# A change to a kernel

A Trainium2 kernel in raw Bass. Each change is traced through the code before it is run; then its result is given, and at the end why.

## The inputs

The reference program's inputs, by name, type and shape:

~~~text
L0_attn_embeddings: float32 [8, 512, 128]
L0_attn_Wq: float32 [16, 128, 8]
L0_attn_bq: float32 [16, 8]
L0_attn_Wk: float32 [16, 128, 8]
L0_attn_bk: float32 [16, 8]
L0_attn_Wv: float32 [16, 128, 8]
L0_attn_bv: float32 [16, 8]
L0_attn_Wo: float32 [128, 128]
L0_attn_bo: float32 [128]
L0_ffn_gate_w: float32 [8, 128]
L0_ffn_gate_b: float32 [8]
L0_ffn_w1: float32 [8, 128, 176]
L0_ffn_b1: float32 [8, 176]
L0_ffn_w3: float32 [8, 128, 176]
L0_ffn_b3: float32 [8, 176]
L0_ffn_w2: float32 [8, 176, 128]
L0_ffn_b2: float32 [8, 128]
L0_ffn_sw1: float32 [128, 176]
L0_ffn_sb1: float32 [176]
L0_ffn_sw3: float32 [128, 176]
L0_ffn_sb3: float32 [176]
L0_ffn_sw2: float32 [176, 128]
L0_ffn_sb2: float32 [128]
L0_c: float32 [8, 128]
L0_wmod: float32 [128, 768]
L1_attn_W_qkv: float32 [128, 384]
L1_attn_b_qkv: float32 [384]
L1_attn_W_proj: float32 [128, 128]
L1_attn_b_proj: float32 [128]
L1_ffn_W_fc: float32 [512, 128]
L1_ffn_W_proj: float32 [128, 512]
L1_c: float32 [8, 128]
L1_wmod: float32 [128, 768]
~~~

## The kernel

This version passes the check below. Parts that the changes do not touch are left out, as marked.

~~~python
from contextlib import ExitStack
import concourse.bass as bass
from concourse import mybir
F32 = mybir.dt.float32
F32R = mybir.dt.float32r
BF16 = mybir.dt.bfloat16
U32 = mybir.dt.uint32
ALU = mybir.AluOpType
ACT = mybir.ActivationFunctionType
AX = mybir.AxisListType
P = 128
NBATCH, SEQ, D = 8, 512, 128
HEADS, DK = 16, 8
TILES = SEQ // P
GROUP = 4
GROUPS = HEADS // GROUP
# ... lines 17 to 26 left out
CH_SA, CH_CA, CH_GA, CH_SB, CH_CB, CH_GB = range(6)
Q_PARTS = (0, 0, 1, 1, 0, 2)
K_PARTS = (0, 1, 0, 1, 2, 0)
ROWS_H = 64
# ... lines 31 to 33 left out
DENS = 1
VW = 32
def offsets(*widths):
    at, where = 0, {}
    for name, width in widths:
# ... lines 39 to 49 left out
def semaphores(nc, ctx, phase, names):
    return {n: ctx.enter_context(nc.semaphore(f"{phase}_{n}")) for n in names.split()}
def wait_apart(s, eng, sem, value):
    eng.wait_ge(sem, value)
    if not isinstance(value, int):
        eng.sem_inc(s["apart"], 1)
def setup_phase(nc, dram, sb):
    x, ident = sb["x"], sb["ident"]
    with ExitStack() as ctx:
        def tile(name, shape, dt=F32):
            return ctx.enter_context(nc.sbuf_tensor(name, shape, dt))
        cT = tile("cT", [P, 2, NBATCH])
        half = tile("c_tanh", [P, 2, NBATCH])
        sil2 = tile("c_silu2", [P, 2, NBATCH])
        sil = tile("c_silu", [P, 2, NBATCH])
        wmod = tile("wmod", [P, 2, 6 * D])
        gsign = tile("gate_sign", [NBATCH, 4 * P])
# ... lines 67 to 73 stand in the diff
        @block.sync
        def _(sp):
            sp.dma_start(cT[:], dram["c"]).then_inc(s["c"], 16)
# ... lines 77 to 141 stand in the diff
            v.scalar_tensor_tensor(gabs[:], gsign[:], -1.0, src, ALU.add, ALU.mult).then_inc(s["chain"], 1)
            v.wait_ge(s["chain"], 3)
            v.tensor_scalar(gmax[:], gabs[:], GATE_MIN, None, ALU.max).then_inc(s["chain"], 1)
# ... lines 145 to 167 stand in the diff
        sp.wait_ge(s["ctx"], b)
    sp.dma_start(sb["den"][:], sb["Oev"][DENS::VW, :, :]).then_inc(s["compact"], 16)
    sp.dma_start(sb["ctxN"][:], sb["Oev"][0::VW // DK, :, :]).then_inc(s["gath"], 16)
def finish_recip(v, sb, s, b):
    v.wait_ge(s["compact"], 16 * (b + 1))
# ... lines 173 to 175 left out
def finish_spread(sp, sb, s, b):
# ... lines 177 to 181 left out
    for i in range(GROUP):
        sp.dma_start(sb["denB"][DK * GROUPS * i:DK * GROUPS * (i + 1), :],
                     sb["rdram"][GROUPS * i:GROUPS * (i + 1), :].unsqueeze(0).to_broadcast([DK, GROUPS, SEQ]))\
          .then_inc(s["dden"], 16)
def finish_context(v, sb, s, b):
    v.wait_ge(s["gath"], 16 * (b + 1))
    v.wait_ge(s["dden"], 16 * GROUP * (b + 1))
    v.tensor_tensor(sb["ctxT"][:], sb["ctxN"][:], sb["denB"][:], ALU.mult).then_inc(s["ctx"], 1)
def finish_weights(p, sb, s, layer, b):
# ... lines 191 to 193 left out
    p.tensor_tensor(sb["wog"][:], sb[f"wo{layer}"], gate[:, b, :], ALU.mult).then_inc(s["wog"], 1)
    p.tensor_tensor(sb["brow"][:], sb["bop"][:, layer, :], gate[0:1, b, :], ALU.mult).then_inc(s["wog"], 1)
def finish_project(pe, sb, s, b, bank):
    pe.wait_ge(s["ctx"], b + 1)
# ... lines 198 to 203 left out
def finish_add(v, sb, s, b, bank):
    xb = sb["x"][:, b * SEQ:(b + 1) * SEQ]
    v.tensor_tensor(xb, xb, bank, ALU.add).then_inc(s["xup"], 1)
def front_stats(v, sb, s, n):
    if n > 0:
        v.wait_ge(s["norm"], n)
    for t in range(TILES):
        last = v.bn_stats(sb["st"][:, t, :], sb["x"][:, n * SEQ + t * P:n * SEQ + (t + 1) * P])
    last.then_inc(s["veps"], 1)
def front_aggregate(v, sb, s, n):
    v.wait_ge(s["veps"], 3 * n + 1)
    for t in range(TILES):
        last = v.bn_aggr(sb["mv"][:, t, :], sb["st"][:, t, :])
    last.then_inc(s["veps"], 1)
    v.wait_ge(s["veps"], 3 * n + 2)
    v.tensor_scalar(sb["nmean"][:], sb["mv"][:, :, 0], -1.0, None, ALU.mult)
    v.tensor_scalar(sb["ve"][:], sb["mv"][:, :, 1], EPS, None, ALU.add).then_inc(s["veps"], 1)
def front_powers(p, sb, s, n):
    p.wait_ge(s["veps"], 3 * n + 3)
    p.tensor_tensor(sb["rstd"][:], sb["ve"][:], sb["mhalf"][:], ALU.pow).then_inc(s["rstd"], 1)
# ... lines 224 to 226 left out
        last = p.tensor_scalar(sb["xn"][:, t, :], sb["x"][:, n * SEQ + t * P:n * SEQ + (t + 1) * P],
                               sb["nmean"][:, t:t + 1], sb["rstd"][:, t:t + 1], ALU.add, ALU.mult)
    last.then_inc(s["norm"], 1)
def front_transpose(pe, sb, s, n, out):
    pe.wait_ge(s["norm"], n + 1)
    for t in range(TILES):
        last = pe.transpose(out[:, t * P:(t + 1) * P], sb["xn"][:, t, :], sb["ident"][:])
    last.then_inc(s["s_fill"], 1)
def front_project(pe, sb, s, layer, which, out):
    w, hT = sb[f"wqkv{layer}"], sb["hT"]
    if which == "v":
        for t in range(TILES):
            last = pe.matmul(out[:, t * P:(t + 1) * P], hT[:, t * P:(t + 1) * P], w[:, 2 * D:3 * D],
                             start=True, stop=True)
    else:
        last = pe.matmul(out, w[:, 0:D] if which == "q" else w[:, D:2 * D], hT[:], start=True, stop=True)
    last.then_inc(s["s_fill"], 1)
def front_hT(nc, sb, s, layer, n, src):
    nc.scalar.activation(sb["hT"][:], src, ACT.Identity, bias=sb["mods"][:, layer, 0, n:n + 1],
                         scale=sb["mods"][:, layer, 1, n:n + 1]).then_inc(s["s_read"], 1)
def front_qk(nc, sb, s, layer, which, src):
    i = "qk".index(which)
    bias = sb[f"bqk{layer}"][:, i:i + 1]
    nc.scalar.activation(sb["parts"][f"{which}0"][:], src, ACT.Identity, bias=bias)
    nc.scalar.activation(sb["full"][which][:], src, ACT.Identity, bias=bias).then_inc(s["s_read"], 1)
def front_v(nc, sb, s, n, src):
    nc.scalar.activation(sb["VP"][:, n % 2, :, :, 0::VW // DK], src.rearrange("p (t h d) -> p t h d", t=TILES, h=HEADS),
                         ACT.Copy).then_inc(s["s_read"], 1)
def front_split(p, sb, s, which, n):
    full, parts = sb["full"][which], sb["parts"]
    k = 2 * n + (1 if which == "q" else 2)
    p.tensor_tensor(full[:], full[:], parts[f"{which}0"][:], ALU.subtract).then_inc(s["r"], 1)
    p.wait_ge(s["r"], k)
    p.tensor_scalar(parts[f"{which}1"][:], full[:], 1.0, 0.0, ALU.mult, ALU.add).then_inc(s["p1"], 1)
    p.wait_ge(s["p1"], k)
    p.tensor_tensor(parts[f"{which}2"][:], full[:], parts[f"{which}1"][:], ALU.subtract).then_inc(s["p2"], 1)
def front_rows(sp, dram, sb, layer, half, sem):
    for r in range(2):
        sp.dma_start(sb["QP"][6 + r::DK, half], dram[f"spareq{layer}"][r]).then_inc(sem, 16)
        sp.dma_start(sb["KP"][6 + r::DK, half], dram[f"sparek{layer}"][r]).then_inc(sem, 16)
def front_stack(sp, sb, s, which, n, read):
    k = 2 * n + (1 + which)
    for part in range(3):
        if part == 0:
            sp.wait_ge(s["s_read"], read)
        elif part == 1:
            sp.wait_ge(s["p1"], k)
        else:
            sp.wait_ge(s["p2"], k)
        for r in range(6):
            if (Q_PARTS, K_PARTS)[which][r] == part:
                sp.dma_start(sb["QK"[which] + "P"][r::DK, n % 2, :, :], sb["parts"]["qk"[which] + str(part)][:])\
                  .then_inc(s["stacked" + "qk"[which]], 16)
def attention_phase(nc, dram, sb, layer):
    causal = layer == 0
    ph = f"at{layer}"
    VP, Oev = sb["VP"], sb["Oev"]
    QP, KP, idb = sb["QP"], sb["KP"], sb["idb"]
    with ExitStack() as ctx:
        def tile(name, shape, dt=F32):
            return ctx.enter_context(nc.sbuf_tensor(f"{ph}_{name}", shape, dt))
# ... lines 288 to 301 left out
        def bank(name, n=1):
            return ctx.enter_context(nc.psum_tensor(f"{ph}_{name}", [P, n, 512], F32))
# ... lines 304 to 307 left out
        mrow = [s[f"rows{g}"] for g in range(GROUPS)]
        block = ctx.enter_context(nc.Block())
        last_b = NBATCH - 1
        ALLG = NBATCH * GROUPS
        BPG = 6 if causal else 8
        LEAD = 11 if causal else 14
        BPB = BPG * GROUPS
        BEATS = BPB * NBATCH
        SHIFT = 0.0 if causal else ALIBI_SHIFT
        LN_AT, Q_AT, K_AT, V_AT, RECIP_AT, CTX_AT, OUT_AT = (
            (14, 17, 20, 6, 9, 17, 19) if causal else (24, 26, 28, 8, 10, 20, 22))
        CHUNKS = ({5: ((0, 0, 256),), 6: ((0, 256, 512),), 7: ((1, 128, 512),), 8: ((3, 384, 512),), 9: ((2, 256, 512),)}
                  if causal else
                  {6: ((0, 0, 256), (0, 256, 512)), 7: ((1, 0, 256),), 8: ((1, 256, 512),), 9: ((2, 0, 256),),
                   10: ((2, 256, 512),), 11: ((3, 0, 256),), 12: ((3, 256, 512),)})
        NCH = sum(len(c) for c in CHUNKS.values())
# ... lines 324 to 329 stand in the diff
        def slots_S(beat):
            if not 0 <= beat < BEATS:
                return []
            G, t = divmod(beat, BPG)
            if causal and t >= 4:
                return [("exp", G, t, t - 4)]
            return [("exp", G, t, 0), ("exp", G, t, 1)]
        def fills(beat):
            out = []
# ... lines 339 to 346 stand in the diff
            return out
        def chunks(beat):
            return [(beat - off) // BPG for off in CHUNKS if (beat - off) % BPG == 0 and 0 <= (beat - off) // BPG < ALLG], \
                   [off for off in CHUNKS if (beat - off) % BPG == 0 and 0 <= (beat - off) // BPG < ALLG]
# ... lines 351 to 357 left out
        for name in (("ln", 0), ("q", 0), ("k", 0), ("v", 0)):
            s_slot[name] = len(s_slot)
        for beat in range(-LEAD, END):
# ... lines 361 to 370 left out
        def _(pe):
            def open_S(name):
                n = s_slot[name]
                if n >= 3:
                    pe.wait_ge(s["s_read"], n - 2)
# ... lines 376 to 381 left out
            def norm_T(n):
                out = open_S(("ln", n))
                front_transpose(pe, sb, s, n, out)
            def project(which, n):
                out = open_S((which, n))
                pe.wait_ge(s["s_read"], s_slot[("ln", n)] + 1)
                front_project(pe, sb, s, layer, which, out)
            def max_T(G):
                out = open_S(("max", G))
                pe.wait_ge(s["nmx"], G + 1)
                pe.transpose(out[0:32, 0:P // 2].bitcast(BF16), nmx[:, G % 2].rearrange("p a c -> p (a c)"),
                             idb[:]).then_inc(s["s_fill"], 1)
            def max_score(G, t):
                b, g = divmod(G, GROUPS)
                out = open_M(("max", G, t))
                if g == 0 and t == 0:
                    if b == 0:
                        pe.wait_ge(s["const"], 64 if not causal else 96)
                    if b == 1:
                        pe.wait_ge(s["const2"], 64)
                    for which in range(2):
                        pe.wait_ge(pk[which], 96 * (b + 1))
                def piece(c, a, qt, at, first):
                    p0, hp = ROWS_H * c, 2 * g + a
                    width = (qt + 1) * P if causal else SEQ
# ... lines 407 to 412 left out
                elif t < 4:
                    qt = 3 - t // 2
                    for c in range(2):
                        rows = slice(ROWS_H * c, ROWS_H * (c + 1))
# ... lines 417 to 420 left out
                else:
                    qt = 5 - t
                    w = (qt + 1) * P
                    for c in range(2):
                        rows = slice(ROWS_H * c, ROWS_H * (c + 1))
# ... lines 426 to 431 left out
            def key_score(G, t, c):
# ... lines 433 to 450 left out
                last.then_inc(s["s_fill"], 1)
# ... lines 452 to 456 left out
            def values(G, off):
                b = G // GROUPS
                for kt, lo, hi in CHUNKS[off]:
                    pe.wait_ge(s["diag"], UNITS * G + UNIT_OF[kt] + 1)
                    if kt == 0 and lo == 0:
                        if G > 0:
                            pe.wait_ge(s["oev"], G)
                        if G % GROUPS == 0:
                            pe.wait_ge(s["s_read"], s_slot[("v", b)] + 1)
# ... lines 466 to 484 left out
            def start_spikes():
                out = open_S(("sln", 0))
                pe.wait_ge(spk["norm"], 1)
                for t in range(TILES):
                    last = pe.transpose(out[:, t * P:(t + 1) * P], sb["xn"][:, t, :], sb["ident"][:])
                last.then_inc(s["s_fill"], 1)
            def start_experts(name):
                out = open_S((name, 0))
                if name == "eln":
                    pe.wait_ge(ex["norm"], 1)
                    for t in range(TILES):
                        last = pe.transpose(out[:, t * P:(t + 1) * P], sb["xn"][:, t, :], sb["ident"][:])
                elif name == "elog":
                    pe.wait_ge(s["s_read"], s_slot[("eln", 0)] + 1)
# ... lines 499 to 501 left out
                else:
                    pe.wait_ge(ex["ch"], ROUTE_STEPS)
                    for t in range(TILES):
                        last = pe.transpose(out[0:ALL_EXP, t * P:(t + 1) * P], sb["route"]["rw"][:, t, :], sb["ident"][:])
                last.then_inc(s["s_fill"], 1)
# ... lines 507 to 516 stand in the diff
                for _, G, t, c in slots_S(beat):
                    key_score(G, t, c)
                for G, off in zip(*chunks(beat)):
                    values(G, off)
                for name in fills(beat):
                    if name[0] == "max":
                        max_T(name[1])
                    elif name[0] == "ln":
                        norm_T(name[1])
                    elif name[0][0] == "e":
                        start_experts(name[0])
                    elif name[0] == "sln":
                        start_spikes()
                    else:
                        project(*name)
# ... lines 532 to 534 left out
        def _(a):
            def filled(name):
                n = s_slot[name]
                a.wait_ge(s["s_fill"], n + 1)
                return Sb[:, n % 3, :]
            def read_hT(n):
                src = filled(("ln", n))
                front_hT(nc, sb, s, layer, n, src)
            def read_qk(which, n):
                src = filled((which, n))
                if n > 0:
                    a.wait_ge(pk["qk".index(which)], 96 * n)
                front_qk(nc, sb, s, layer, which, src)
            def read_v(n):
                src = filled(("v", n))
                if n >= 2:
                    a.wait_ge(s["pv"], NCH * GROUPS * (n - 1))
                front_v(nc, sb, s, n, src)
            def shift_rows(G):
                src = filled(("max", G))
                if G >= 2:
                    a.wait_ge(mrow[(G - 2) % GROUPS], 32 * ((G - 2) // GROUPS + 1))
                nc.scalar.activation(nrow[:, G % 2, :], src[0:32, 0:P // 2].bitcast(BF16), ACT.Copy)\
                  .then_inc(s["s_read"], 1)
            def exp(G, t, c):
# ... lines 560 to 570 left out
                nc.scalar.activation(dst, src, ACT.Exp).then_inc(s["s_read"], 1)
            def start_spikes():
                src = filled(("sln", 0))
                nc.scalar.activation(sb["hT"][:], src, ACT.Identity, bias=sb["mods"][:, 1, 2, 0:1],
                                     scale=sb["mods"][:, 1, 3, 0:1]).then_inc(s["s_read"], 1)
            def start_experts(name):
                src = filled((name, 0))
                if name == "eln":
                    nc.scalar.activation(sb["hT"][:], src, ACT.Identity, bias=sb["mods"][:, 0, 2, 0:1],
                                         scale=sb["mods"][:, 0, 3, 0:1]).then_inc(s["s_read"], 1)
                elif name == "elog":
                    nc.scalar.activation(sb["route"]["raw"][:], src[:, 0:TILES * EXPERTS].rearrange("p (t e) -> p t e", t=TILES),
                                         ACT.Copy).then_inc(s["s_read"], 1)
                else:
                    nc.scalar.activation(sb["rwT0"][:], src[0:ALL_EXP, :], ACT.Copy).then_inc(s["s_read"], 1)
            def read_O(G):
                b, g = divmod(G, GROUPS)
                a.wait_ge(s["pv"], NCH * (G + 1))
                if g == 0 and b > 0:
# ... lines 590 to 600 stand in the diff
                G, off = divmod(beat - OEV_AT, BPG)
                if off == 0 and 0 <= G < ALLG:
                    read_O(G)
                if causal and divmod(beat, BPB) == (4, 12):
# ... lines 605 to 611 left out
                for name in fills(beat):
                    if name[0] == "max":
                        shift_rows(name[1])
                    elif name[0] == "ln":
                        read_hT(name[1])
                    elif name[0] == "v":
                        read_v(name[1])
# ... lines 619 to 625 left out
        def _(v):
            def reduce_max(G, t):
# ... lines 628 to 634 left out
                elif t < 4:
# ... lines 636 to 641 left out
                                    src[:, :, 0:2 * (qt + 1) * P].rearrange("p c (a w) -> p c a w", a=2),
                                    AX.X, ALU.max).then_inc(s["m_read"], 1)
            def add_out(b):
                n = m_slot[("out", b)]
                v.wait_ge(s["m_fill"], n + 1)
# ... lines 647 to 663 stand in the diff
                if causal and (n, at) == (4, 3):
                    v.wait_ge(sb["experts_loaded"], 48)
                    v.tensor_scalar(sb["hi"]["w1"][:], sb["w_raw"]["w1"][:], 1.0, None, ALU.mult).then_inc(ex["hi1"], 1)
                if causal and (n, at) == (4, 15):
                    v.wait_ge(ex["hi1"], 1)
                    v.tensor_tensor(sb["lo"]["w1"][:], sb["w_raw"]["w1"][:], sb["hi"]["w1"][:].bitcast(F32), ALU.subtract)\
                     .then_inc(ex["lo1"], 1)
                if causal and (n, at) == (5, 3):
                    v.wait_ge(ex["hi3"], 1)
                    v.tensor_tensor(sb["lo"]["w3"][:], sb["w_raw"]["w3"][:], sb["hi"]["w3"][:].bitcast(F32), ALU.subtract)
                if causal and (n, at) == (6, 10):
                    expert_stats(v, sb, ex, 0)
                if causal and (n, at) == (6, 14):
                    v.wait_ge(s["s_fill"], s_slot[("ln", last_b)] + 1)
                    expert_normalise(v, sb, ex, 0)
                if causal and (n, at) == (6, 23):
                    v.wait_ge(s["s_read"], s_slot[("elog", 0)] + 1)
# ... lines 681 to 687 left out
                if not causal and (n, at) == (6, 12):
                    v.wait_ge(s["norm"], NBATCH)
                    spike_stats(v, sb, spk, 0)
                if not causal and (n, at) == (6, 16):
                    v.wait_ge(s["s_fill"], s_slot[("ln", last_b)] + 1)
# ... lines 693 to 695 left out
                if not causal and (n, at) == (7, 6):
                    v.wait_ge(s["s_fill"], s_slot[("sln", 0)] + 1)
# ... lines 698 to 703 left out
        def _(p):
            def normalise(n):
                if n > 0:
                    p.wait_ge(s["s_fill"], s_slot[("ln", n - 1)] + 1)
                front_normalise(p, sb, s, n)
            def split(which, n):
                p.wait_ge(s["s_read"], s_slot[(which, n)] + 1)
                front_split(p, sb, s, which, n)
            def shifts(G):
                p.wait_ge(s["m_read"], m_slot[("max", G, BPG - 1)] + 1)
                if G >= 2:
                    p.wait_ge(s["s_fill"], s_slot[("max", G - 2)] + 1)
                top = mx[:, G % 2].rearrange("p c a t -> p (c a t)")
                p.tensor_scalar(nm32[:, G % 2, :], top, -1.0, SHIFT, ALU.mult, ALU.add)
                p.tensor_scalar(nmx[:, G % 2, 0, :], top, -1.0, SHIFT, ALU.mult, ALU.add).then_inc(s["nm0"], 1)
# ... lines 719 to 721 left out
            def decayed(n):
                p.wait_ge(s["s_read"], s_slot[("v", n)] + 1)
                cols = VD[:, n % 2, :, :, 0::VW // DK]
                p.tensor_tensor(cols, VP[:, n % 2, 0:TILES - 1, :, 0::VW // DK],
                                decay[:].unsqueeze(1).unsqueeze(3).to_broadcast([P, TILES - 1, HEADS, DK]),
                                ALU.mult).then_inc(s["vd"], 1)
            def diagonal(G, u):
                if not causal:
                    p.wait_ge(s["s_read"], s_slot[("exp", G, 2 * u + 1, 1)] + 1)
                    g = G % GROUPS
                    blocks = E[:, u, :, u * P:(u + 1) * P]
                    p.tensor_tensor(blocks, blocks, factor[:, GROUP * g:GROUP * (g + 1), :], ALU.mult)\
                     .then_inc(s["diag"], 1)
                    return
                p.wait_ge(s["s_read"], s_slot[("exp", G, 2 * u + 1, 1)] + 1)
                if u == 0:
                    diags = (E0[:, G % 2, :, 0:P],)
                elif u == 1:
                    diags = (E13[:, G % 2, :, 0:P], E13[:, G % 2, :, SEQ - P:SEQ])
                else:
                    diags = (E2[:, G % 2].rearrange("p c (a q) -> p (c a) q", a=2)[:, :, 0:P],)
                for blocks in diags:
# ... lines 744 to 755 stand in the diff
                for half in range(2):
                    p.tensor_scalar(VD[:, half, :, :, DENS], decay[:].unsqueeze(1).to_broadcast([P, TILES - 1, HEADS]),
                                    1.0, 0.0, ALU.mult, ALU.add)
                decayed(0)
            for beat in range(-LEAD, END + 2):
                if beat >= 2 and (beat - 2) % 2 == 0:
                    G, t = divmod(beat - 2, BPG)
                    if G < ALLG:
                        diagonal(G, t // 2)
                n, at = divmod(beat, BPB)
# ... lines 766 to 778 stand in the diff
                if causal and (n, at) == (6, 12):
                    expert_powers(p, sb, ex, 0)
                if causal and (n, at) == (6, 18):
                    p.wait_ge(s["s_read"], s_slot[("eln", 0)] + 1)
                    expert_split(p, sb, ex, 0, sb["h_hi0"][:], sb["h_lo0"][:])
                if not causal and at == V_AT + 1 and 1 <= n + 1 <= last_b:
                    decayed(n + 1)
                if at == OUT_AT + 3 and 0 <= n <= last_b:
                    if n == 0 and causal:
                        p.wait_ge(sb["gates_ready"], 16)
                    finish_weights(p, sb, s, layer, n)
        @block.sync
        def _(sp):
            def stack(n, which):
                if n >= 2:
                    sp.wait_ge(s["s_fill"], done_S(n - 2))
                front_stack(sp, sb, s, which, n, s_slot[("qk"[which], n)] + 1)
            def send_rows(G):
                b, g = divmod(G, GROUPS)
                sp.wait_ge(s["s_read"], s_slot[("max", G)] + 1)
                for part in range(2):
# ... lines 800 to 824 stand in the diff
                    for name in ("wfc", "wproj"):
                        sp.dma_start(sb[name][:], dram[name]).then_inc(spk["load"], 16)
                if b == last_b - 1 and causal:
                    sp.wait_ge(ex["lo1"], 1)
                    sp.dma_start(sb["w_raw"]["w1"][:], dram["sel"]).then_inc(ex["sel"], 16)
                if b > 0:
                    finish_gather(sp, sb, s, b - 1)
                send_rows(GROUPS * b + 2)
                if b > 0:
                    finish_spread(sp, sb, s, b - 1)
                send_rows(GROUPS * b + 3)
                if b < last_b:
                    send_rows(GROUPS * b + 4)
def expert_stats(v, sb, s, bn):
    r = sb["route"]
    for t in range(TILES):
        last = v.bn_stats(r["st"][:, t, :], sb["x"][:, bn * SEQ + t * P:bn * SEQ + (t + 1) * P])
# ... lines 842 to 844 left out
        last = v.bn_aggr(r["mv"][:, t, :], r["st"][:, t, :])
    last.then_inc(s["stats"], 1)
    v.wait_ge(s["stats"], 2 * bn + 2)
    v.tensor_scalar(r["ve"][:], r["mv"][:, :, 1], EPS, None, ALU.add).then_inc(s["veps"], 1)
def expert_powers(p, sb, s, bn):
    p.wait_ge(s["veps"], bn + 1)
    p.tensor_tensor(sb["route"]["rstd"][:], sb["route"]["ve"][:], sb["mhalf"][:], ALU.pow).then_inc(s["rstd"], 1)
# ... lines 852 to 854 left out
        last = v.tensor_scalar(sb["xn"][:, t, :], sb["x"][:, bn * SEQ + t * P:bn * SEQ + (t + 1) * P],
                               sb["route"]["mv"][:, t, 0:1], sb["route"]["rstd"][:, t:t + 1], ALU.subtract, ALU.mult)
    last.then_inc(s["norm"], 1)
def expert_split(p, sb, s, bn, h_hi, h_lo):
    p.tensor_scalar(h_hi, sb["hT"][:], 1.0, 0.0, ALU.mult, ALU.add).then_inc(s["hhi"], 1)
    p.wait_ge(s["hhi"], bn + 1)
    p.tensor_tensor(h_lo, sb["hT"][:], h_hi.bitcast(F32), ALU.subtract).then_inc(s["hlo"], 1)
def route_step(v, s, bn, k, ins):
    ins.then_inc(s["ch"], 1)
    v.wait_ge(s["ch"], ROUTE_STEPS * bn + k)
# ... lines 865 to 870 left out
def route_exp(nc, a, sb, s, bn):
    a.wait_ge(s["ch"], ROUTE_STEPS * bn + 2)
# ... lines 873 to 883 left out
        last = v.max(r["m8"][:, t, :], r["bi"][:, t, :])
    route_step(v, s, bn, 7, last)
    for t in range(TILES):
        last = v.max_index(r["i8"][:, t, :], r["m8"][:, t, :], r["bi"][:, t, :])
# ... lines 888 to 894 left out
    route_step(v, s, bn, 10, v.tensor_tensor(r["k1"][:], numbers, chosen(0), ALU.is_equal))
    route_step(v, s, bn, 11, v.tensor_tensor(r["k2"][:], numbers, chosen(1), ALU.is_equal))
# ... lines 897 to 899 left out
def expert_phase(nc, dram, sb):
    x, ident, gate, mods = sb["x"], sb["ident"], sb["gateB0"], sb["mods"]
    gate_w, b1, b3 = (sb[n] for n in ("gate_w", "b1", "b3"))
    R_ROWS = R_LOW + ALL_EXP
    with ExitStack() as ctx:
        def tile(name, shape, dt=F32):
            return ctx.enter_context(nc.sbuf_tensor(f"ex_{name}", shape, dt))
# ... lines 907 to 917 left out
        def bank(name, n=1):
            return ctx.enter_context(nc.psum_tensor(f"ex_{name}", [P, n, 512], F32))
        Ab, Bb, Rb, Yb, Tb = bank("Ab", 2), bank("Bb", 2), bank("Rb", 2), bank("Yb"), bank("Tb")
        s = sb["ex"]
        at = sb["attention"]
# ... lines 923 to 925 left out
        last_b = NBATCH - 1
# ... lines 927 to 941 left out
        def _(p):
            def split(bn, half):
                if bn >= 2:
                    p.wait_ge(s["up"], N * bn - N)
                p.wait_ge(s["hT"], bn + 1)
                expert_split(p, sb, s, bn, h_hi[half][:], h_lo[half][:])
            def update_x(b):
                xb = x[:, bass.ds(b * SEQ, SEQ)]
                wait_apart(s, p, s["t1"], b + 1)
                p.tensor_tensor(xb, xb, t1[:], ALU.add).then_inc(s["xup"], 1)
            def body(b, half):
# ... lines 953 to 961 left out
                if b == last_b:
                    front_powers(p, sb, nx, 1)
                    p.wait_ge(nx["s_fill"], 1)
                    front_normalise(p, sb, nx, 1)
                    for i, which in enumerate("qk"):
                        p.wait_ge(nx["s_read"], 2 + i)
                        front_split(p, sb, nx, which, 0)
            p.memset(rwr[:].bitcast(F32), 0.0).then_inc(s["zero"], 1)
# ... lines 970 to 972 left out
        def _(a):
            def read_hT(bn):
                a.wait_ge(s["fill"], 3 * bn + (LN + 1))
                if not is_int(bn, 0):
                    a.wait_ge(s["hlo"], bn)
                nc.scalar.activation(hT[:], Tb[:, 0, :], ACT.Identity, bias=mods[:, 0, 2, bass.ds(bn, 1)],
                                     scale=mods[:, 0, 3, bass.ds(bn, 1)]).then_inc(s["hT"], 1)
                a.wait_ge(s["hT"], bn + 1)
                a.sem_inc(s["free"], 1)
# ... lines 982 to 1106 left out
        def _(pe):
            def norm_T(bn):
                if not is_int(bn, 0):
                    pe.wait_ge(s["free"], 3 * bn + LN)
                pe.wait_ge(s["norm"], bn + 1)
                for t in range(TILES):
                    last = pe.transpose(Tb[:, 0, t * P:(t + 1) * P], xn[:, t, :], ident[:])
                last.then_inc(s["fill"], 1)
# ... lines 1115 to 1193 left out
        last = v.bn_stats(sb["st"][:, t, :], sb["x"][:, bn * SEQ + t * P:bn * SEQ + (t + 1) * P])
# ... lines 1195 to 1197 left out
        last = v.bn_aggr(sb["mv"][:, t, :], sb["st"][:, t, :])
# ... lines 1199 to 1207 left out
        last = v.tensor_scalar(sb["xn"][:, t, :], sb["x"][:, bn * SEQ + t * P:bn * SEQ + (t + 1) * P],
                               sb["mv"][:, t, 0:1], sb["rstd"][:, t:t + 1], ALU.subtract, ALU.mult)
    last.then_inc(s["norm"], 1)
def spike_phase(nc, dram, sb, out):
    x, ident, gate, mods = (sb[n] for n in ("x", "ident", "gateB1", "mods"))
    wfc, wproj, xn = sb["wfc"], sb["wproj"], sb["xn"]
    FT = FFN // P
    last_b = NBATCH - 1
    with ExitStack() as ctx:
        def tile(name, shape, dt=F32):
            return ctx.enter_context(nc.sbuf_tensor(f"sp_{name}", shape, dt))
# ... lines 1219 to 1223 left out
        def bank(name, n=1):
            return ctx.enter_context(nc.psum_tensor(f"sp_{name}", [P, n, 512], F32))
# ... lines 1226 to 1228 left out
        at = sb["attention"]
        block = ctx.enter_context(nc.Block())
        @block.gpsimd
        def _(p):
            def gated(b):
# ... lines 1234 to 1241 left out
                p.tensor_tensor(xb, xb, t1[:], ALU.add).then_inc(s["xup"], 1)
            p.tensor_scalar(gate, gate, 1.0 / STEPS, 0.0, ALU.mult, ALU.add).then_inc(s["gate"], 1)
# ... lines 1244 to 1250 left out
        def _(sp):
            finish_gather(sp, sb, at, last_b)
            finish_spread(sp, sb, at, last_b)
            for b in range(NBATCH):
                sp.wait_ge(s["xup"], b + 1)
                sp.dma_start(out[b].rearrange("(t p) d -> p t d", p=P),
                             x[:, b * SEQ:(b + 1) * SEQ].rearrange("p (t d) -> p t d", t=TILES))\
                  .then_inc(sb["stored"], 16)
            sp.wait_ge(sb["stored"], 16 * NBATCH)
        @block.tensor
        def _(pe):
            def norm_T(bn):
                if bn >= 2:
                    pe.wait_ge(s["hT"], bn)
                pe.wait_ge(s["norm"], bn + 1)
                for t in range(TILES):
                    last = pe.transpose(Tb[:, 0, t * P:(t + 1) * P], xn[:, t, :], ident[:])
                last.then_inc(s["fill"], 1)
# ... lines 1269 to 1282 left out
            pe.wait_ge(s["load"], 32)
# ... lines 1284 to 1295 left out
        def _(a):
            def read_hT(bn):
                a.wait_ge(s["fill"], bn + 1)
                if bn >= 2:
                    a.wait_ge(s["up"], FT * (bn - 1))
                nc.scalar.activation(hT[bn % 2][:], Tb[:, 0, :], ACT.Identity, bias=mods[:, 1, 2, bn:bn + 1],
                                     scale=mods[:, 1, 3, bn:bn + 1]).then_inc(s["hT"], 1)
# ... lines 1303 to 1321 left out
        def _(v):
            def level(b, k):
# ... lines 1324 to 1329 left out
                else:
                    v.wait_ge(s["lvl"], STEPS * b + k)
                    v.scalar_tensor_tensor(out, src, levels[k], out, ALU.is_gt, ALU.add).then_inc(s["lvl"], 1)
            for b in range(NBATCH + 1):
# ... lines 1334 to 1342 left out
                if b == 2:
                    v.wait_ge(s["proj"], 1)
                    finish_add(v, sb, at, last_b, Pb[:, 0, :])
                    v.wait_ge(at["xup"], NBATCH)
# ... lines 1347 to 1349 left out
def build(nc, dram, out):
    with ExitStack() as ctx:
        sb = {}
# ... lines 1353 to 1355 left out
        tile("ident", [P, P])
        tile("mhalf", [P, TILES])
        tile("mods", [P, 2, 4, NBATCH])
# ... lines 1359 to 1364 left out
        tile("VP", [P, 2, TILES, HEADS, VW])
        tile("wog", [P, P])
        tile("brow", [1, P])
        tile("bop", [1, 2, P])
# ... lines 1369 to 1379 left out
        sb["parts"] = {n: ctx.enter_context(nc.sbuf_tensor(n, [P, SEQ], BF16)) for n in ("q0", "q1", "q2", "k0", "k1", "k2")}
        sb["full"] = {n: ctx.enter_context(nc.sbuf_tensor(f"full_{n}", [P, SEQ], F32)) for n in "qk"}
        sb["at"] = [semaphores(
            nc, ctx, f"at{layer}", "const const2 table veps rstd norm s_fill s_read m_fill m_read stackedq stackedk "
            "rows0 rows1 rows2 rows3 r p1 p2 nm0 nmx diag vd vdz pv oev compact gath rden rdram dden ctx wog xup")
            for layer in range(2)]
        tile("ones", [1, P])
        sb["gates_dram"] = nc.dram_tensor("gates_dram", (NBATCH, 4 * P), F32, kind="Internal").ap()
        sb["rdram"] = nc.dram_tensor("rdram", (HEADS, SEQ), F32, kind="Internal").ap()
        sb["keep"] = ctx
        tile("gate_rows", [NBATCH, 4 * P])
        tile("gates", [P, NBATCH, 4 * P])
        tile("columns", [P, COLUMNS["end"]])
        tile("rows", [P, ROWS["end"]])
        tile("b2", [ALL_EXP, D])
        for layer in range(2):
            for i, n in enumerate("AB"):
                k = 2 * layer + i
                sb[f"gate{n}{layer}"] = sb["gates"][:, :, k * P:(k + 1) * P]
        for whole, parts in (("columns", COLUMNS), ("rows", ROWS)):
# ... lines 1400 to 1406 stand in the diff
        with ExitStack() as expert_ctx:
            def expert_tile(name, shape, dt=F32):
                return expert_ctx.enter_context(nc.sbuf_tensor(f"ex_{name}", shape, dt))
            sb["ex"] = semaphores(nc, expert_ctx, "ex", "loaded sel zero hi1 lo1 hi3 stats veps rstd norm fill free hT hhi "
                                  "hlo proj ch exp rwT rhi rlo up u3 z th hh down y t1 xup")
# ... lines 1412 to 1414 left out
            sb["w2"] = expert_tile("w2", [P, HTILES, D])
# ... lines 1416 to 1419 left out
            sb["route"] = {n: expert_tile(n, [P, TILES] + shape, dt) for n, shape, dt in (
# ... lines 1421 to 1423 left out
                ("k1", [EXPERTS], F32), ("k2", [EXPERTS], F32), ("k12", [EXPERTS], F32), ("rw", [ALL_EXP], F32))}
# ... lines 1425 to 1465 left out
    for layer in range(2):
# ... lines 1467 to 1527 left out
    for whole, parts in (("columns", COLUMNS), ("rows", ROWS)):
# ... lines 1529 to 1532 left out
def kernel(**inputs):
# ... lines 1534 to 1538 left out
    dram = {n: nc.dram_tensor(f"in_{n}", a.shape, mybir.dt.from_np(a.dtype), kind="ExternalInput").ap()
# ... lines 1540 to 1544 left out
~~~

## The check

Each version is built for the chip and then run in the instruction-level simulator with its race detector on. The run must end, and the outputs must be finite and agree with the reference within bounds. A version can fail by a data race, a semaphore race, a deadlock, NaN or inf, wrong values, a read of memory that it has not written, or a refusal by the build. The simulator fills memory that was never written with NaN and refuses most reads of bytes that still belong to an earlier tile.

## Change 1, to the kernel above

~~~diff
--- before.py
+++ after.py
@@ -67,7 +67,8 @@
         gabs = tile("gate_abs", [NBATCH, 4 * P])
         gmax = tile("gate_max", [NBATCH, 4 * P])
         ps = ctx.enter_context(nc.psum_tensor("setup_ps", [P, 3, 512], F32))
-        s = semaphores(nc, ctx, "su", "c x0 wmod load zero ident tanh sil mm chain")
+        fb = ctx.enter_context(nc.psum_tensor("setup_front", [P, 4, 512], F32))
+        s = semaphores(nc, ctx, "su", "c x0 wmod columns load zero ident tanh sil mm mods scaled chain vp")
         front = sb["at"][0]
         s["apart"] = sb["apart"]
         block = ctx.enter_context(nc.Block())
@@ -77,65 +78,102 @@
             sp.dma_start(x[:, 0:SEQ].rearrange("p (t d) -> p t d", t=TILES),
                          dram["x"][0].rearrange("(t p) d -> p t d", p=P)).then_inc(s["x0"], 16)
             sp.dma_start(wmod[:], dram["wmod"]).then_inc(s["wmod"], 16)
-            sp.dma_start(sb["columns"][:], dram["columns"]).then_inc(s["load"], 16)
-            sp.dma_start(sb["rows"][:], dram["rows"].partition_broadcast(P)).then_inc(s["load"], 16)
-            sp.dma_start(sb["b2"][:], dram["b2"]).then_inc(s["load"], 16)
-            sp.dma_start(x[:, SEQ:].rearrange("p (m d) -> p m d", d=D),
-                         dram["x"][1:].rearrange("b (t p) d -> p (b t) d", p=P)).then_inc(sb["x_rest"], 16)
+            sp.dma_start(sb["columns"][:], dram["columns"]).then_inc(s["columns"], 16)
             front_rows(sp, dram, sb, 0, 0, front["const"])
             for name in ("maskq", "maskk"):
                 sp.dma_start(sb[name][:], dram[name]).then_inc(front["const"], 16)
-            sp.wait_ge(s["load"], 48)
+            sp.dma_start(x[:, SEQ:2 * SEQ].rearrange("p (t d) -> p t d", t=TILES),
+                         dram["x"][1].rearrange("(t p) d -> p t d", p=P)).then_inc(sb["x1"], 16)
+            sp.dma_start(sb["rows"][:], dram["rows"].partition_broadcast(P)).then_inc(s["load"], 16)
+            sp.dma_start(sb["b2"][:], dram["b2"]).then_inc(s["load"], 16)
+            front_stack(sp, sb, front, 0, 0, 2)
             sp.wait_ge(s["chain"], 5)
             sp.dma_start(sb["gates_dram"], sb["gate_rows"][:]).then_inc(sb["gates_sent"], 16)
+            sp.wait_ge(s["load"], 32)
         @block.gpsimd
         def _(g):
+            g.memset(sb["mhalf"][:], -0.5)
             g.memset(ident[:], 0.0).then_inc(s["zero"], 1)
-            g.memset(sb["mhalf"][:], -0.5)
-            g.memset(sb["ones"][:], 1.0)
-            g.memset(sb["VP"][:], 0.0).then_inc(s["zero"], 1)
             g.wait_ge(s["zero"], 1)
             g.affine_select(out=ident[:], in_=ident[:], compare_op=ALU.not_equal, fill=1.0, base=0,
                             pattern=[[-1, P]], channel_multiplier=1).then_inc(s["ident"], 1)
-            g.wait_ge(s["zero"], 2)
-            g.memset(sb["VP"][:, :, :, :, DENS:DENS + 1], 1.0)
+            g.memset(sb["ones"][:], 1.0)
+            g.memset(sb["VP"][:], 0.0).then_inc(s["zero"], 1)
             front_powers(g, sb, front, 0)
             front_normalise(g, sb, front, 0)
+            g.wait_ge(s["zero"], 2)
+            g.memset(sb["VP"][:, :, :, :, DENS:DENS + 1], 1.0).then_inc(s["vp"], 1)
+            g.wait_ge(front["s_read"], 2)
+            front_split(g, sb, front, "q", 0)
         @block.scalar
         def _(a):
             a.wait_ge(s["c"], 16)
             nc.scalar.activation(half[:], cT[:], ACT.Tanh, scale=0.5).then_inc(s["tanh"], 1)
+            a.wait_ge(s["mods"], 1)
+            a.wait_ge(front["s_fill"], 1)
+            front_hT(nc, sb, front, 0, 0, fb[:, 0, :])
+            a.wait_ge(s["scaled"], 1)
+            for i, which in enumerate("qk"):
+                a.wait_ge(front["s_fill"], 2 + i)
+                front_qk(nc, sb, front, 0, which, fb[:, 1 + i, :])
+            a.wait_ge(s["vp"], 1)
+            a.wait_ge(front["s_fill"], 4)
+            front_v(nc, sb, front, 0, fb[:, 3, :])
+            front_stack(a, sb, front, 1, 0, 3)
         @block.tensor
         def _(t):
+            def modulation(layer, i):
+                ch = (CH_SA, CH_CA, CH_SB, CH_CB)[i]
+                k = layer * 4 + i
+                return t.matmul(ps[:, 1, k * NBATCH:(k + 1) * NBATCH], wmod[:, layer, ch * D:(ch + 1) * D],
+                                sil[:, layer, :], start=True, stop=True)
             t.wait_ge(s["sil"], 1)
             t.wait_ge(s["wmod"], 16)
+            modulation(0, 0)
+            modulation(0, 1).then_inc(s["mm"], 1)
             for layer in range(2):
                 for i, ch in enumerate((CH_GA, CH_GB)):
                     k = 2 * layer + i
                     last = t.matmul(ps[0:NBATCH, 0, k * P:(k + 1) * P], sil[:, layer, :],
                                     wmod[:, layer, ch * D:(ch + 1) * D], start=True, stop=True)
             last.then_inc(s["mm"], 1)
-            for layer in range(2):
-                for i, ch in enumerate((CH_SA, CH_CA, CH_SB, CH_CB)):
-                    k = layer * 4 + i
-                    last = t.matmul(ps[:, 1, k * NBATCH:(k + 1) * NBATCH], wmod[:, layer, ch * D:(ch + 1) * D],
-                                    sil[:, layer, :], start=True, stop=True)
+            t.wait_ge(s["ident"], 1)
+            front_transpose(t, sb, front, 0, fb[:, 0, :])
+            t.wait_ge(s["scaled"], 1)
+            t.wait_ge(front["s_read"], 1)
+            for i, which in enumerate("qkv"):
+                front_project(t, sb, front, 0, which, fb[:, 1 + i, :])
+            for layer, i in ((0, 2), (0, 3), (1, 0), (1, 1), (1, 2), (1, 3)):
+                last = modulation(layer, i)
             last.then_inc(s["mm"], 1)
-            t.wait_ge(s["load"], 48)
             for layer in range(2):
                 last = t.matmul(ps[0:1, 2, layer * P:(layer + 1) * P], sb[f"bv{layer}"], sb[f"wo{layer}"],
                                 start=True, stop=True)
             last.then_inc(s["mm"], 1)
         @block.vector
         def _(v):
-            v.wait_ge(s["x0"], 16)
-            front_stats(v, sb, front, 0)
-            front_aggregate(v, sb, front, 0)
+            def modulated(layer, i):
+                k = layer * 4 + i
+                return v.tensor_scalar(sb["mods"][:, layer, i, :], ps[:, 1, k * NBATCH:(k + 1) * NBATCH],
+                                       float(i % 2), None, ALU.add)
+            def scale(layer):
+                for name, width in (("wqkv", D), ("bqk", 1)):
+                    w = sb[f"{name}{layer}"][:, 0:width]
+                    last = v.tensor_scalar(w, w, float(DK) ** -0.5, None, ALU.mult)
+                return last
             v.wait_ge(s["tanh"], 1)
             v.scalar_tensor_tensor(sil2[:], half[:], 1.0, cT[:], ALU.add, ALU.mult).then_inc(s["chain"], 1)
             v.wait_ge(s["chain"], 1)
             v.tensor_scalar(sil[:], sil2[:], 0.5, None, ALU.mult).then_inc(s["sil"], 1)
+            v.wait_ge(s["x0"], 16)
+            front_stats(v, sb, front, 0)
+            front_aggregate(v, sb, front, 0)
             v.wait_ge(s["mm"], 1)
+            modulated(0, 0)
+            modulated(0, 1).then_inc(s["mods"], 1)
+            v.wait_ge(s["columns"], 16)
+            scale(0).then_inc(s["scaled"], 1)
+            v.wait_ge(s["mm"], 2)
             src = ps[0:NBATCH, 0, :]
             v.tensor_scalar(gsign[:], src, 0.0, 2.0, ALU.is_ge, ALU.mult).then_inc(s["chain"], 1)
             v.wait_ge(s["chain"], 2)
@@ -145,23 +183,27 @@
             v.wait_ge(s["chain"], 4)
             v.scalar_tensor_tensor(sb["gate_rows"][:], gsign[:], -1.0, gmax[:], ALU.add, ALU.mult)\
              .then_inc(s["chain"], 1)
-            v.wait_ge(s["mm"], 2)
-            for layer in range(2):
-                for i in range(4):
-                    k = layer * 4 + i
-                    v.tensor_scalar(sb["mods"][:, layer, i, :], ps[:, 1, k * NBATCH:(k + 1) * NBATCH],
-                                    float(i % 2), None, ALU.add)
             v.wait_ge(s["ident"], 1)
             v.tensor_copy(sb["idb"][:], ident[:])
-            v.wait_ge(s["load"], 48)
+            scale(1)
+            full, parts = sb["full"]["k"], sb["parts"]
+            v.wait_ge(front["s_read"], 3)
+            v.wait_ge(front["r"], 1)
+            v.tensor_tensor(full[:], full[:], parts["k0"][:], ALU.subtract).then_inc(front["r"], 1)
+            v.wait_ge(front["r"], 2)
+            v.wait_ge(front["p1"], 1)
+            v.tensor_copy(parts["k1"][:], full[:]).then_inc(front["p1"], 1)
+            v.wait_ge(front["p1"], 2)
+            v.wait_ge(front["p2"], 1)
+            v.tensor_tensor(parts["k2"][:], full[:], parts["k1"][:], ALU.subtract).then_inc(front["p2"], 1)
+            v.wait_ge(s["mm"], 3)
+            for layer, i in ((0, 2), (0, 3), (1, 0), (1, 1), (1, 2), (1, 3)):
+                modulated(layer, i)
+            v.wait_ge(s["mm"], 4)
+            v.wait_ge(s["load"], 32)
             for layer in range(2):
-                for name, width in (("wqkv", D), ("bqk", 1)):
-                    w = sb[f"{name}{layer}"][:, 0:width]
-                    v.tensor_scalar(w, w, float(DK) ** -0.5, None, ALU.mult)
-            v.wait_ge(s["mm"], 3)
-            for layer in range(2):
-                v.tensor_tensor(sb["bop"][:, layer, :], ps[0:1, 2, layer * P:(layer + 1) * P], sb[f"bo{layer}"][0:1, :],
-                                ALU.add)
+                last = v.tensor_tensor(sb["bop"][:, layer, :], ps[0:1, 2, layer * P:(layer + 1) * P],
+                                       sb[f"bo{layer}"][0:1, :], ALU.add)
 def finish_gather(sp, sb, s, b):
     sp.wait_ge(s["oev"], GROUPS * (b + 1))
     if b > 0:
@@ -324,6 +366,8 @@
         OEV_AT = max(CHUNKS)
         END = BEATS + OEV_AT - BPG + 1
         NEXT_FILLS = {(6, 16): "eln", (6, 20): "elog", (7, 10): "erw"} if causal else {(6, 20): "sln"}
+        EARLY = {-2: "ln", 1: "q", 4: "k"} if causal else {}
+        FIRST = 2 if causal else 1
         UNITS = 3 if causal else 4
         UNIT_OF = {0: 0, 1: 1, 3: 1, 2: 2} if causal else {0: 0, 1: 1, 2: 2, 3: 3}
         CH_DONE = (2, 4, 5) if causal else (2, 4, 6, 8)
@@ -339,8 +383,10 @@
             if (beat + 4) % BPG == 0 and 0 <= (beat + 4) // BPG < ALLG:
                 out.append(("max", (beat + 4) // BPG))
             n, at = divmod(beat, BPB)
+            if beat in EARLY:
+                out.append((EARLY[beat], 1))
             for name, when, lead in (("ln", LN_AT, 2), ("q", Q_AT, 2), ("k", K_AT, 2), ("v", V_AT, 1)):
-                if at == when and 1 <= n + lead <= last_b:
+                if at == when and (FIRST if lead == 2 else 1) <= n + lead <= last_b:
                     out.append((name, n + lead))
             if (n, at) in NEXT_FILLS:
                 out.append((NEXT_FILLS[(n, at)], 0))
@@ -507,10 +553,6 @@
             def out_proj(b):
                 out = open_M(("out", b))
                 finish_project(pe, sb, s, b, out[:, 0, :]).then_inc(s["m_fill"], 1)
-            if causal:
-                norm_T(0)
-                for which in "qkv":
-                    project(which, 0)
             for beat in range(-LEAD, END):
                 if m_of(beat) is not None:
                     max_score(*m_of(beat))
@@ -590,11 +632,6 @@
                     a.wait_ge(s["gath"], 16 * b)
                     a.wait_ge(s["compact"], 16 * b)
                 nc.scalar.activation(Oev[:, g, :], Ob[:, 0, :], ACT.Copy).then_inc(s["oev"], 1)
-            if causal:
-                read_hT(0)
-                read_qk("q", 0)
-                read_qk("k", 0)
-                read_v(0)
             for beat in range(-LEAD, END):
                 for _, G, t, c in slots_S(beat):
                     exp(G, t, c)
@@ -647,17 +684,19 @@
                 finish_add(v, sb, s, b, Mb[:, 2 * (n % 2), :])
                 v.wait_ge(s["xup"], b + 1)
                 v.sem_inc(s["m_read"], 1)
-            if causal:
-                v.wait_ge(sb["x_rest"], 16)
-                front_stats(v, sb, s, 1)
-                front_aggregate(v, sb, s, 1)
             for beat in range(-LEAD, END):
                 if m_of(beat) is not None:
                     reduce_max(*m_of(beat))
                 if out_of(beat) is not None:
                     add_out(out_of(beat))
                 n, at = divmod(beat, BPB)
+                if causal and beat == -8:
+                    v.wait_ge(sb["x1"], 16)
+                    front_stats(v, sb, s, 1)
+                    front_aggregate(v, sb, s, 1)
                 if at == LN_AT - 7 and 2 <= n + 2 <= last_b:
+                    if causal and n == 0:
+                        v.wait_ge(sb["x_rest"], 16)
                     front_stats(v, sb, s, n + 2)
                 if at == LN_AT - 6 and 2 <= n + 2 <= last_b:
                     front_aggregate(v, sb, s, n + 2)
@@ -744,12 +783,7 @@
                     last = p.affine_select(out=blocks, in_=blocks, compare_op=ALU.is_ge, fill=0.0, base=0,
                                            pattern=[[0, GROUP], [1, P]], channel_multiplier=-1)
                 last.then_inc(s["diag"], 1)
-            if causal:
-                split("q", 0)
-                split("k", 0)
-                front_powers(p, sb, s, 1)
-                normalise(1)
-            else:
+            if not causal:
                 p.memset(VD[:], 0.0).then_inc(s["vdz"], 1)
                 p.wait_ge(s["table"], 32)
                 p.wait_ge(s["vdz"], 1)
@@ -766,13 +800,18 @@
                 G, off = divmod(beat + LEAD - BPG, BPG)
                 if off == 0 and 0 <= G < ALLG:
                     shifts(G)
+                if causal and beat == -7:
+                    front_powers(p, sb, s, 1)
+                    normalise(1)
+                if causal and beat in EARLY and beat > 0:
+                    split(EARLY[beat], 1)
                 if at == LN_AT - 4 and 2 <= n + 2 <= last_b:
                     front_powers(p, sb, s, n + 2)
                 if at == LN_AT - 3 and 2 <= n + 2 <= last_b:
                     normalise(n + 2)
-                if at == Q_AT + 1 and 1 <= n + 2 <= last_b:
+                if at == Q_AT + 1 and FIRST <= n + 2 <= last_b:
                     split("q", n + 2)
-                if at == K_AT + 1 and 1 <= n + 2 <= last_b:
+                if at == K_AT + 1 and FIRST <= n + 2 <= last_b:
                     split("k", n + 2)
                 if not causal and (n, at) in ((6, 13), (7, 3)):
                     spike_powers(p, sb, spk, n - 6)
@@ -800,25 +839,30 @@
                     sp.dma_start(QP[R_SHIFT + part::ROWS_H, b % 2, 2 * g:2 * g + 2, :],
                                  nrow[16 * part:16 * part + 16, G % 2, :]).then_inc(mrow[g], 16)
             if causal:
-                stack(0, 0)
-                stack(0, 1)
                 front_rows(sp, dram, sb, layer, 1, s["const2"])
             else:
                 sp.dma_start(decay[:], dram["decay"]).then_inc(s["table"], 16)
                 sp.dma_start(factor[:], dram["alibi"]).then_inc(s["table"], 16)
+            send_rows(0)
             if causal:
-                sp.wait_ge(sb["gates_sent"], 16)
-                sp.dma_start(sb["gates"][:], sb["gates_dram"].partition_broadcast(P)).then_inc(sb["gates_ready"], 16)
-            send_rows(0)
+                sp.dma_start(sb["x"][:, 2 * SEQ:].rearrange("p (m d) -> p m d", d=D),
+                             dram["x"][2:].rearrange("b (t p) d -> p (b t) d", p=P)).then_inc(sb["x_rest"], 16)
             for b in range(NBATCH):
-                if b < last_b:
-                    if b == 0:
-                        sp.wait_ge(s["const2"], 64)
+                if b == 0:
+                    sp.wait_ge(s["const2"], 64)
+                if b == 0 and causal:
+                    send_rows(1)
+                    stack(1, 0)
+                    stack(1, 1)
+                elif b < last_b:
                     stack(b + 1, 0)
-                send_rows(GROUPS * b + 1)
-                if b < last_b:
+                    send_rows(GROUPS * b + 1)
                     stack(b + 1, 1)
+                else:
+                    send_rows(GROUPS * b + 1)
                 if b == 0 and causal:
+                    sp.wait_ge(sb["gates_sent"], 16)
+                    sp.dma_start(sb["gates"][:], sb["gates_dram"].partition_broadcast(P)).then_inc(sb["gates_ready"], 16)
                     for dst, src in ((sb["w_raw"]["w1"], "w1"), (sb["w_raw"]["w3"], "w3"), (sb["w2"], "w2")):
                         sp.dma_start(dst[:], dram[src]).then_inc(sb["experts_loaded"], 16)
                 if b == 0 and not causal:
@@ -1400,7 +1444,7 @@
             names = list(parts)
             for n, after in zip(names, names[1:]):
                 sb[n] = sb[whole][:, parts[n]:parts[after]]
-        for n in ("x_rest", "gates_sent", "gates_ready", "stored", "apart"):
+        for n in ("x1", "x_rest", "gates_sent", "gates_ready", "stored", "apart"):
             sb[n] = ctx.enter_context(nc.semaphore(n))
         sb["sp"] = semaphores(nc, ctx, "sp", "load stats veps rstd norm fill hT up relu sq down lvl gate proj t1 xup")
         setup_phase(nc, dram, sb)
~~~

### Trace

1. Hunks in order.
 - Setup allocation: adds PSUM `fb` [P,4,512] beside `ps` [P,3,512]; adds semaphores `columns`, `mods`, `scaled`, `vp`.
 - Setup sync: `columns` gets its own semaphore, `load` drops to rows and b2, x batch 1 goes to `x1`, the q stack for batch 0 is issued here, and `load` 32 is waited last.
 - Setup gpsimd: memsets reordered, `vp` added, split of q 0 added.
 - Setup scalar: hT, q, k, v reads for batch 0, then the k stack on its own queue.
 - Setup tensor: modulations split in two, transpose and projections into `fb`.
 - Setup vector: two mods first, scaling split by layer, k split for batch 0.
 - Attention: `EARLY`, `FIRST`, the batch-0 front removed, stats/powers/normalise of batch 1 moved to beats -8 and -7, x for batches 2 to 7 loaded here, sync order changed for b == 0.
 - Build: semaphore `x1`.

2. Space. `ps` takes 3 banks and `fb` 4, so 7 of 8. No SBUF tile is added. Five semaphores are added; the printed lists stay well below 256.

3. Semaphore `mm` on PE: 1 after modulation (0,1), 2 after the gates, 3 after six more modulations, 4 after the bv products. Vector waits for 1, 2, 3, 4 before the matching reads. Could PE write `ps` bank 1 while vector reads it? The second batch of modulations follows `t.wait_ge(s["scaled"], 1)`. That increment sits on the last op of `scale(0)`, issued after both `modulated(0, ...)` reads on the strict-FIFO vector queue. The collision is closed. `start=True` clears written bits, not data, and each modulation is a single matmul. Gate reads are in bank 0 while PE writes `fb`, bank 1 or bank 2.

4. Weights. The old `load` 48 wait on PE is gone. PE reads `wqkv0`, `bv`, `wo`; vector reaches `scaled` only after `v.wait_ge(s["columns"], 16)`, so PE is behind the columns DMA. `bv` and `wo` feed a full-partition contraction, which fits `columns`; the table itself is left out. `bo{layer}[0:1, :]` sits in rows, and vector waits `load` 32 before `bop`. `scale(1)` touches only the first D columns of `wqkv1` and one of `bqk1`, while PE reads layer 0 weights and bv/wo.

5. gpsimd. `mhalf` is written before the ident memset that increments `zero`, and `g.wait_ge(s["zero"], 1)` follows in the same FIFO, well before `front_powers`. The VP memset raises `zero` to 2, and the DENS memset waits for 2, then raises `vp`. Scalar waits `vp` before `front_v`, which writes columns 0, 4, ..., 28; DENS is column 1. No core can overtake another between the VP memset and the DENS memset, since a wait stands between these two writes.

6. Counts for the front. PE: transpose gives `s_fill` 1, q 2, k 3, v 4. Scalar: hT gives `s_read` 1, q 2, k 3, v 4. Transpose waits ident and `norm` 1; hT waits `mods` 1 and `s_fill` 1; projections wait `s_read` 1; q and k reads wait `scaled`, which covers `bqk0`. Four slots are thus used, matching `s_slot` 0 to 3, still assigned before the beat loop. Slot 4 (max 0, beat -4) asks for `s_read` 2, already reached; `Sb` belongs to the next block.

7. Shared counters of the two split engines. g: `r` 1, `p1` 1, `p2` 1. Vector waits `r` 1 before its own `r` increment, then `r` 2; waits `p1` 1, increments to 2; waits `p2` 1, increments to 2. Can `p1` >= 1, waited by sync for q, be met by the k increment? No: vector's increment happens only after `v.wait_ge(front["p1"], 1)`. Likewise `p1` 2 and `p2` 2, waited by scalar for k, need vector's own op. Each value has one possible producer.

8. Cycle search in setup. Sync's first DMAs have no waits. Vector reaches `scaled` through tanh, x0, mm 1 and columns. PE needs ident, norm 1, scaled and s_read 1. Scalar's hT needs mods and s_fill 1. g raises `vp` before waiting `s_read` 2. Vector's k part needs s_read 3 and g's `r` 1. Scalar reaches its stack after v, needing vector's `p1` 2 and `p2` 2, neither of which needs scalar beyond s_read 3. Sync's q stack comes before `chain` 5, and vector's chain ops do not wait on it. No cycle.

9. Stacks. `K_PARTS` gives 3, 2 and 1 DMAs, 96 in all. Sources `parts` and targets QP/KP outlive setup. Could batch-1 k DMAs from sync count towards the 96 of batch 0 from scalar? `read_qk("k", 1)` waits `pk[1]` 96 first, and `stack(1, 1)` waits for the `s_read` that follows. The two queues therefore never have that semaphore in flight together. The same wait guards rewriting k0, k1 and k2.

10. Fills with BPB 24. Beats: max 0 at -4, ln 1 at -2, q 1 at 1, max 1 at 2, k 1 at 4, v 1 at 6, ln 2 at 14, q 2 at 17, k 2 at 20. The old beats -10, -7, -4 are excluded by `FIRST` 2. PE, scalar and the slot table all use `fills`, so the order agrees. Each name of batch 1 appears once.

11. Batch 1 normalisation. Vector at beat -8 waits `x1` and `norm` 1, raising `veps` to 4, 5, 6. g at -7 waits 6 and `s_fill` 1, then writes `xn`; transpose at -2 waits `norm` 2. `hT` is rewritten at ln 1, after all batch-0 projections, and v 1 at beat 6 reads it before ln 2 at 14. Splits at beats 1 and 4 use k = 3 and 4, following the 2 left by setup; the regular ones begin at 18 and 21.

12. x for batches 2 to 7. The destination starts at 2*SEQ and holds 6*512 columns, and the source `x[1]` and `x[2:]` cover the rest. Stats of batch 2 run at beat 7, where n == 0, behind `v.wait_ge(sb["x_rest"], 16)`. g's normalise follows through `veps`, and later vector adds follow in FIFO. Batch 1 is behind `x1` on the same engine.

13. Sync order, causal b = 0: rows 0 (beat -4), x DMA, const2, rows 1 (beat 2), stack q 1 (1), stack k 1 (4), gates, experts, rows 2 (8), rows 3 (14), rows 4 (20). PE needs rows 1 at beat 6, both stacks at max_score of G = 4, beat 24 - 11 = 13, and rows 2 at beat 12. Shifts of G = 1 run on g at beat 1, before split q 1. `gates_ready` is needed only at beat 22. Middle b = 3: stack, rows 13, stack, as before. Last b = 7: rows 29, no stack. The non-causal b = 0 takes the `elif`, the old order.

14. Block crossing. Phase-local DMA semaphores c, x0, wmod, columns and load are all waited to full. `x1`, `const`, the stacked pair and `gates_sent` are persistent, and `const` still totals 96 for PE.

15. Weighing. No fault follows from the printed lines. The riskiest new access is the pair of engines sharing `r`, `p1`, `p2`, closed by vector's waits for 1 before each increment; next is PE's second write of `ps` bank 1, closed by `scaled`. What remains is in the omitted lines (m/s slot bookkeeping, column tables). The forecast is a pass.

Verdict before the run: it passes the check (chance of passing: 80 in 100).

### Result

The version passed the check. It also gave the right result on a Trainium2 chip.

## Why change 1 passed

A near version failed with a data race:

~~~text
RaceCondition: Single-core race (core 0)
READ(mhalf) without proper synchronization with prior op WRITE(mhalf) which is Pool instruction #6, but this READ is only synchronized with Pool instructions through #5.
Prior Instruction I-80 :  PL Memset out=[dt.float32@mhalf_set:[[4, 128], [1, 4]]] mode=Const constant=3204448256 
Current Instruction I-88 :  PL TensorTensor wait:S[at0_veps]>=3 out=[dt.float32@rstd_set:[[4, 128], [1, 4]]] in=[dt.float32@ve_set:[[4, 128], [1, 4]], dt.float32@mhalf_set:[[4, 128], [1, 4]]] op=AluOpType.pow  update:S[at0_rstd]++1
~~~

From that version to this one:

~~~diff
--- before.py
+++ after.py
@@ -93,6 +93,6 @@
         @block.gpsimd
         def _(g):
+            g.memset(sb["mhalf"][:], -0.5)
             g.memset(ident[:], 0.0).then_inc(s["zero"], 1)
-            g.memset(sb["mhalf"][:], -0.5)
             g.wait_ge(s["zero"], 1)
             g.affine_select(out=ident[:], in_=ident[:], compare_op=ALU.not_equal, fill=1.0, base=0,
~~~

The tightest place is the Pool queue in setup. The change moves `front_powers(g, sb, front, 0)` ahead of `g.wait_ge(s["zero"], 2)`. Its `pow` reads `sb["mhalf"]`, whose memset raises no semaphore. The only earlier Pool wait on a Pool result is `g.wait_ge(s["zero"], 1)`, met by the completion of the `ident` memset. The `mhalf` memset now stands before that memset, so the wait covers it.

The near version had the two memsets the other way round. Its message says so: the write of `mhalf` is Pool instruction #6, while the read is "only synchronized with Pool instructions through #5". The wait on `at0_veps` orders `ve`, which comes from the Vector engine, and says nothing about the Pool memset.

The kernel before the change had the near version's order of the two memsets. It was protected because `g.wait_ge(s["zero"], 2)`, met after the later `VP` memset, preceded `front_powers`.

The rule is the checker's, from the message: a Pool read of Pool-written bytes, with no drain between them, needs a wait that covers the write. The Trainium skill's GPSIMD page asks for it where a different core wrote the partitions. Here both operands span the same 128 partitions, so harm to the near version on the chip is doubtful, and not run. The passing version was right on the chip.

The trace in hindsight. The forecast was right. Step 5 decided it: it noted that `mhalf` is written before the ident memset that raises `zero`, and that the wait for 1 comes before `front_powers`. It did not say that the old protection, the wait for 2, now comes after the read, and step 15 ranked the shared `r`, `p1`, `p2` counters as riskiest instead. Steps 3, 6, 7, 9, 10, 11 and 13 recount correctly: four slots, 3 + 2 + 1 DMAs making 96, `veps` 6, beat 13. Steps 4, 6, 9 and 13 lean partly on left-out lines: the column table, `Sb`, `pk`, `m_of`. The clean run settles those doubts for the checker, and the chip gave the right result.

To carry over. When a Pool instruction is moved ahead of a semaphore wait, list every operand that Pool itself wrote and find an earlier wait whose increment sits on that write or on a later Pool compute instruction, or an explicit drain; a wait on another engine's result does not by itself cover it.
